# A change to a kernel

A Trainium2 kernel in Tile. Each change is traced through the code before it is run; then its result is given, and at the end why.

## The inputs

From the reference program:

~~~python
kernel_name = 'mk_seq_postln_d1_jaxref_r8_f9eae1'
_drawn_inputs = setup_inputs
def setup_inputs(seed: int=0):
    np.random.seed(seed)
    _w = jnp.asarray
    def _L0_attn_setup():
        import jax, jax.numpy as jnp
        import numpy as np
        import math
        B, S, HID = (2, 500, 128)
        H, W, STRIDE = (16, 64, 32)
        D = HID // H
        key = jax.random.key(seed)
        ks = jax.random.split(key, 10)
        std = 0.02
        inp = {'hidden_states': jax.random.normal(ks[0], (B, S, HID), dtype=jnp.float32), 'Wq': jax.random.normal(ks[1], (HID, HID), dtype=jnp.float32) * std, 'bq': jnp.zeros((HID,), dtype=jnp.float32), 'Wk': jax.random.normal(ks[2], (HID, HID), dtype=jnp.float32) * std, 'bk': jnp.zeros((HID,), dtype=jnp.float32), 'Wv': jax.random.normal(ks[3], (HID, HID), dtype=jnp.float32) * std, 'bv': jnp.zeros((HID,), dtype=jnp.float32), 'Wo': jax.random.normal(ks[4], (HID, HID), dtype=jnp.float32) * std, 'bo': jnp.zeros((HID,), dtype=jnp.float32), 'pos_bias': jax.random.normal(ks[5], (H, W, W), dtype=jnp.float32) * std}
        return inp
    _L0_attn_in = _L0_attn_setup()
    def _L0_ffn_setup():
        import jax, jax.numpy as jnp
        import numpy as np
        TOP_K = 2
        key = jax.random.key(seed)
        k0, k1, k2, k3, k4 = jax.random.split(key, 5)
        B, S, D, H, E = (4, 256, 128, 256, 8)
        x = jax.random.normal(k0, (B, S, D), dtype=jnp.float32)
        router_w = jax.random.normal(k1, (E, D), dtype=jnp.float32) * D ** (-0.5)
        w_gate = jax.random.normal(k2, (E, D, H), dtype=jnp.float32) * D ** (-0.5)
        w_up = jax.random.normal(k3, (E, D, H), dtype=jnp.float32) * D ** (-0.5)
        w_down = jax.random.normal(k4, (E, H, D), dtype=jnp.float32) * H ** (-0.5)
        return {'x': x, 'router_w': router_w, 'w_gate': w_gate, 'w_up': w_up, 'w_down': w_down}
    _L0_ffn_in = _L0_ffn_setup()
    _d = {'L0_attn_hidden_states': _L0_attn_in['hidden_states'], 'L0_attn_Wq': _L0_attn_in['Wq'], 'L0_attn_bq': _L0_attn_in['bq'], 'L0_attn_Wk': _L0_attn_in['Wk'], 'L0_attn_bk': _L0_attn_in['bk'], 'L0_attn_Wv': _L0_attn_in['Wv'], 'L0_attn_bv': _L0_attn_in['bv'], 'L0_attn_Wo': _L0_attn_in['Wo'], 'L0_attn_bo': _L0_attn_in['bo'], 'L0_attn_pos_bias': _L0_attn_in['pos_bias'], 'L0_ffn_router_w': _L0_ffn_in['router_w'], 'L0_ffn_w_gate': _L0_ffn_in['w_gate'], 'L0_ffn_w_up': _L0_ffn_in['w_up'], 'L0_ffn_w_down': _L0_ffn_in['w_down']}
    _x0 = _d['L0_attn_hidden_states']
    _d['L0_attn_hidden_states'] = jax.random.normal(jax.random.fold_in(jax.random.key(seed), 1), (32, 256, 128), dtype=_x0.dtype)
    del _x0
    return _d
def setup_inputs(seed=0):
    import zlib
    import numpy as np
    out = dict(_drawn_inputs(seed))
    spreads = {'L0_attn_bq': (0.0, 0.8),
     'L0_attn_bk': (0.0, 2.0),
     'L0_attn_bv': (0.0, 0.1),
     'L0_attn_bo': (0.0, 0.1)}
    factors = {'L0_attn_Wq': 7.716, 'L0_attn_Wk': 7.525, 'L0_attn_pos_bias': 26.638}
    for name, (base, spread) in spreads.items():
        noise = np.random.default_rng([zlib.crc32(name.encode()), seed]).standard_normal(out[name].shape)
        drawn = base * np.exp(spread * noise) if base else spread * noise
        out[name] = jnp.asarray(drawn.astype(out[name].dtype))
    for name, factor in factors.items():
        out[name] = (out[name] * factor).astype(out[name].dtype)
    return out
~~~

## The kernel

This version passes the check below. Parts that the changes do not touch are left out, as marked.

~~~python
from collections import defaultdict
from contextlib import ExitStack
import concourse.bass as bass
import concourse.tile as tile
from concourse import mybir
from concourse.masks import make_identity
F32 = mybir.dt.float32
F16 = mybir.dt.float16
I32 = mybir.dt.int32
U32 = mybir.dt.uint32
AF = mybir.ActivationFunctionType
ALU = mybir.AluOpType
AX = mybir.AxisListType
PSUM = bass.MemoryType.PSUM
DRAM = bass.MemoryType.DRAM
E = mybir.EngineType
EPS = 1e-5
T = 256
UP = 8.0
WUP = 64.0
RW = 130
KU = 4 * (8 * 1024 + 32)
class Rstd:
    def __init__(self, nc, sp, mv, eps, tables):
        self.nc, self.mv, self.tables, self.eps = nc, mv, tables, eps
        n = mv.shape[1]
        self.t = [sp.tile([128, n], F32, name=f"rs{i}") for i in range(4)]
        v, l, r, t = self.t
        nc.vector.tensor_scalar(v, mv[:, :, 1], EPS, None, ALU.add)
        if not tables:
            nc.vector.tensor_scalar(l.bitcast(I32), v.bitcast(I32), 1, None, ALU.logical_shift_right)
            nc.vector.tensor_scalar(r.bitcast(I32), l.bitcast(I32), -1, 0x5F3759DF, ALU.mult, ALU.add)
        nc.vector.tensor_scalar(v, v, -0.5, None, ALU.mult)
    def root(self):
        v, l, r, t = self.t
        if self.tables:
            self.nc.scalar.activation(l, self.mv[:, :, 1], AF.Ln, bias=self.eps)
            self.nc.scalar.activation(r, l, AF.Exp, scale=-0.5)
# ... lines 39 to 47 stand in the diff
class Moe:
    def __init__(self, ctx, tc, chunks, identF, router_w, w_gate, w_up, w_down):
        nc = tc.nc
        self.tc, self.nc, self.identF = tc, nc, identF
        self.NC = [512 * c for c in chunks]
        self.w_in = (w_gate, w_up, w_down)
        self.router_w = router_w
        self.CAP = max(self.NC) + T
        self.NI = [(2 * n + 8 * (T - 1)) // T for n in self.NC]
        cst = ctx.enter_context(tc.tile_pool(name="mcst", bufs=1))
        dp = ctx.enter_context(tc.tile_pool(name="mdram", bufs=1, space=DRAM))
        self.cst = cst
        self.xs = [dp.tile([8 * self.CAP + T, RW], F32, name=f"xs{c}") for c in range(2)]
        self.ys = [dp.tile([2 * NC, 128], F32, name=f"ys{c}") for c, NC in enumerate(self.NC)]
        self.w16 = dp.tile([8, 128, 1536], F16, name="w16")
        self.tab = {}
        self.st = {}
# ... lines 65 to 71 left out
        self.cnt = [cst.tile([128, NC // 128 + 1, 8], F32, name=f"cnt{c}") for c, NC in enumerate(self.NC)]
        self.ids = [cst.tile([128, NC // 128, 2], I32, name=f"ids{c}") for c, NC in enumerate(self.NC)]
# ... lines 74 to 77 left out
    def consts(self, mis):
# ... lines 79 to 85 left out
        nc.gpsimd.tensor_scalar(self.eoff, self.eoff, float(self.CAP), None, ALU.mult)
        for c in range(2):
            nc.gpsimd.tensor_copy(self.cnt[c][:, 0, :], self.eoff)
        for c, NC in enumerate(self.NC):
            nc.gpsimd.iota(self.ids[c].rearrange("p n c -> p c n"), [[NC, 2], [128, NC // 128]], base=0, channel_multiplier=1)
        nc.gpsimd.memset(self.pad, 0.0)
        nc.gpsimd.memset(self.pad[:, :, 128:129].bitcast(I32), 2 * max(self.NC))
# ... lines 93 to 95 left out
        nc.tensor.transpose(t[:, 0:8], self.rw, self.identF[0:8, 0:8])
        nc.vector.tensor_copy(self.rwT[:, 0:8], t[:, 0:8])
    def weights(self, e, sp):
        nc = self.nc
        w_gate, w_up, w_down = self.w_in
        wf = sp.tile([128, 3, 256], F32, name="wf", bufs=1)
# ... lines 102 to 104 left out
        wh = sp.tile([128, 3, 2, 256], F16, name="wh", bufs=1)
        def conv():
            nc.scalar.activation(wh[:, :, 0, :], wf, AF.Copy, scale=WUP)
            nc.vector.scalar_tensor_tensor(wh[:, :, 1, :], wf, WUP, wh[:, :, 0, :], ALU.mult, ALU.subtract)
        def put():
            nc.sync.dma_start(out=self.w16[e], in_=wh.rearrange("p a b c -> p (a b c)"))
        return conv, put
    def route1(self, d, sp, mis):
        nc = self.nc
        tp = mis()
        for i in range(4):
            nc.tensor.transpose(tp[:, 128 * i:128 * i + 128], d["xo"][:, i, 0, 0:128], self.identF)
        d["x1T"] = sp.tile([128, 512], F32, name="x1T", bufs=1)
        nc.scalar.copy(d["x1T"], tp)
    def route2(self, d, sp, mis):
# ... lines 120 to 123 left out
        d["lg"] = sp.tile([128, 128], F32, name="lg", bufs=1)
        nc.scalar.copy(d["lg"], lp[:, 0:128])
    def route3(self, d, sp, mis):
        nc, v = self.nc, self.nc.vector
        lp = mis()
        nc.tensor.transpose(lp[:, 0:128], d["lg"], self.identF)
        L = lp[:, 0:128].rearrange("p (i e) -> p i e", e=32)[:, :, 0:8]
        m = d["rm"] = sp.tile([128, 2, 4], F32, name="rm")
# ... lines 132 to 137 left out
        for c in range(2):
            v.tensor_reduce(m[:, c], src, AX.X, ALU.max)
            v.tensor_tensor(k, src, m[:, c].unsqueeze(2).broadcast_to([128, 4, 8]), ALU.is_equal)
            v.tensor_tensor(k, k, pr, ALU.mult)
            v.tensor_reduce(km, k, AX.X, ALU.max)
            v.tensor_tensor(oh[:, c], pr, km.unsqueeze(2).broadcast_to([128, 4, 8]), ALU.is_equal)
            if c == 0:
                v.scalar_tensor_tensor(L2, oh[:, 0], -3.0e38, L, ALU.mult, ALU.add)
                src = L2
        d["M"] = sp.tile([128, 4, 8], F16, name="rM")
        v.tensor_tensor(d["M"], oh[:, 0], oh[:, 1], ALU.add)
    def route4(self, d, sp, mis):
        nc = self.nc
        rp = d["rp"] = mis()
        Mf = d["M"].rearrange("p i e -> p (i e)")
        nc.tensor.matmul(rp[:, 0:32], self.tri, Mf, start=True, stop=True, skip_group_check=True)
# ... lines 154 to 162 stand in the diff
        cnt = self.cnt[ch]
        for i in range(4):
            v.tensor_tensor(cnt[:, t0 + i + 1, :], cnt[:, t0 + i, :], rp[:, 32 + 8 * i:40 + 8 * i], ALU.add)
        R = sp.tile([128, 4, 8], F32, name="rR")
        v.tensor_tensor(R, rp[:, 0:32].rearrange("p (i e) -> p i e", e=8), cnt[:, t0:t0 + 4, :], ALU.add)
        v.tensor_tensor(oh, oh, R.unsqueeze(1).broadcast_to([128, 2, 4, 8]), ALU.mult)
        pf = sp.tile([128, 2, 4], F32, name="rpf")
        v.tensor_reduce(pf, oh, AX.X, ALU.add)
        d["pi"] = sp.tile([128, 2, 4], I32, name="rpi")
        v.tensor_copy(d["pi"], pf)
        ex = d["rex"]
        g = sp.tile([128, 2, 4], F32, name="rg")
        if d["tables"]:
            v.tensor_scalar(ex, ex, 1.0, None, ALU.add)
            v.reciprocal(g, ex)
        else:
            v.tensor_scalar(g, ex, 0.5, 0.5, ALU.mult, ALU.add)
        gs = sp.tile([128, 4], F32, name="rgs")
# ... lines 181 to 187 stand in the diff
        for c in range(2):
            ins = self.nc.gpsimd.indirect_dma_start(
                out=self.xs[ch], out_offset=bass.IndirectOffsetOnAxis(d["pi"][:, c, i:i + 1].bitcast(U32), 0),
                in_=d["xo"][:, i, c, :], in_offset=None)
            self.apart(ins, f"xs{ch}")
    def table(self, ch, sp):
        nc = self.nc
        v = nc.vector
        NI = self.NI[ch]
        last = self.cnt[ch][:, self.NC[ch] // 128, :]
        li = sp.tile([128, 8], I32, name="tli", bufs=1)
        v.tensor_copy(li, last)
        n = sp.tile([128, 8], F32, name="tn", bufs=1)
        v.tensor_tensor(n, last, self.eoff, ALU.subtract)
        MG = 12582912.0
        c = sp.tile([128, 8], F32, name="tcnt", bufs=1)
        v.tensor_scalar(c, n, 1.0 / T, (T - 1) / (2.0 * T), ALU.mult, ALU.add)
        v.tensor_scalar(c, c, MG, None, ALU.add)
        v.tensor_scalar(c, c, MG, None, ALU.subtract)
        C = sp.tile([128, 8], F32, name="tC", bufs=1)
        v.tensor_copy(C[:, 0:1], c[:, 0:1])
        for e in range(1, 8):
            v.tensor_tensor(C[:, e:e + 1], C[:, e - 1:e], c[:, e:e + 1], ALU.add)
        w = sp.tile([128, 8], F32, name="tw", bufs=1)
        v.tensor_scalar(w, c, -float(T), float(self.CAP), ALU.mult, ALU.add)
        it = sp.tile([128, NI], F32, name="ti", bufs=1)
        nc.gpsimd.iota(it, [[1, NI]], base=0, channel_multiplier=0, allow_small_or_imprecise_dtypes=True)
        mk = sp.tile([128, NI, 8], F32, name="tmk", bufs=1)
        v.tensor_tensor(mk, C.unsqueeze(1).broadcast_to([128, NI, 8]), it.unsqueeze(2).broadcast_to([128, NI, 8]), ALU.is_le)
        ef = sp.tile([128, NI], F32, name="tef", bufs=1)
        v.tensor_reduce(ef, mk, AX.X, ALU.add)
        v.tensor_tensor(mk, mk, w.unsqueeze(1).broadcast_to([128, NI, 8]), ALU.mult)
        bf = sp.tile([128, NI], F32, name="tbf", bufs=1)
        v.tensor_reduce(bf, mk, AX.X, ALU.add)
        v.scalar_tensor_tensor(bf, it, float(T), bf, ALU.mult, ALU.add)
        tab = self.tab[ch] = sp.tile([128, (NI + 1) // 2 * 2, 2], I32, name=f"ttab{ch}", bufs=1)
        v.memset(tab, 0)
        v.tensor_scalar(tab[:, 0:NI, 0], bf, float(8 * self.CAP), None, ALU.min)
        v.tensor_scalar(tab[:, 0:NI, 1], ef, 7.0, None, ALU.min)
        for h in range(2):
            rs = nc.values_load_multi_w_load_instructions(li[0:1, 4 * h:4 * h + 4], engines=(E.Pool,), min_val=0, max_val=8 * self.CAP)[1]
            for r in rs:
                self.apart(nc.gpsimd.dma_start(out=self.xs[ch][bass.ds(r, T)].rearrange("(p i) c -> p i c", p=128), in_=self.pad), f"xs{ch}")
    def load(self, ch, i):
        nc = self.nc
        if i % 2 == 0:
            r = nc.values_load_multi_w_load_instructions(
                self.tab[ch][0:1, i:i + 2, :].rearrange("o i c -> o (i c)"), engines=(E.SP,), min_val=0, max_val=8 * self.CAP)[1]
            self.regs[i] = (r[0], r[1].with_bounds(min_val=0, max_val=7))
            self.regs[i + 1] = (r[2], r[3].with_bounds(min_val=0, max_val=7))
        rb, re = self.regs.pop(i)
        xg, w = self.ring()
        nc.sync.dma_start(out=xg, in_=self.xs[ch][bass.ds(rb, T)].rearrange("(p i) c -> p i c", p=128))
        nc.sync.dma_start(out=w.rearrange("p a b c -> p (a b c)"), in_=self.w16[bass.ds(re, 1)].rearrange("o p c -> p (o c)"))
        self.st[ch, i] = dict(xg=xg, w=w)
    def xpose(self, ch, i):
        nc, d = self.nc, self.st[ch, i]
        tp = self.mis()
# ... lines 246 to 254 stand in the diff
        gu = []
        for a in range(2):
            g = self.big(a, i)
            for f in range(2):
                for k, (hw, hx) in enumerate(((0, 0), (0, 1), (1, 0))):
# ... lines 260 to 273 stand in the diff
        yp = d["yp"] = self.ypool(i)
        for c in range(2):
            n = 0
            for f in range(2):
                for hx, hw in ((0, 0), (0, 1), (1, 0)):
                    nc.tensor.matmul(yp[:, 128 * c:128 * c + 128], hh[:, hx, 256 * f + 128 * c:256 * f + 128 * c + 128], w[:, 2, hw, 128 * f:128 * f + 128],
                                     start=(c == 0 and n == 0), stop=(n == 5), skip_group_check=True)
                    n += 1
    def put(self, ch, i):
# ... lines 283 to 324 stand in the diff
    den=(10, 1), rden=(10, 3), rmul=(12, -1), merge=(12, 5), aload=(-18, 5),
    smax0=(-14, 4), smax1=(-13, 4), smax2=(-12, 4), smax3=(-11, 4), smax4=(-10, 4), smax5=(-9, 4), smax6=(-8, 4),
    mput=(-7, 5), mget=(-5, 6), kload=(-8, 7),
# ... lines 328 to 343 stand in the diff
    NS = 4
    scale = 8.0 ** -0.5
    cst = ctx.enter_context(tc.tile_pool(name="acst", bufs=1))
    dpool = ctx.enter_context(tc.tile_pool(name="adram", bufs=1, space=DRAM))
    sp = ctx.enter_context(tc.tile_pool(name="sp", bufs=2))
    qxp = ctx.enter_context(tc.tile_pool(name="qxp", bufs=3))
    ptp = ctx.enter_context(tc.tile_pool(name="ptp", bufs=2))
    psp = ctx.enter_context(tc.tile_pool(name="psp", bufs=1))
    pam = ctx.enter_context(tc.tile_pool(name="pam", bufs=3, space=PSUM))
    pb = ctx.enter_context(tc.tile_pool(name="pb", bufs=3, space=PSUM))
    pv = ctx.enter_context(tc.tile_pool(name="pv", bufs=1, space=PSUM))
    w_sb = {nm: cst.tile([128, 128], F32, name=f"w{nm}") for nm in ("q", "k", "v", "o")}
# ... lines 356 to 359 left out
    epst = cst.tile([128, 1], F32, name="epst")
# ... lines 361 to 366 left out
    kbf = [cst.tile([128, 4096], F16, name=f"kbd{i}") for i in range(3)]
    kbt = [t[0:100].rearrange("p (u j h k) -> p u j h k", u=4, j=8, h=4) for t in kbf]
    kaf = [cst.tile([128, 8192], F16, name=f"ka{i}") for i in range(2)]
    ka = [t[0:96].rearrange("p (u a j h k) -> p u a j h k", u=4, a=2, j=8, h=4) for t in kaf]
    xgs = [cst.tile([128, 2, RW], F32, name=f"xg{i}") for i in range(8)]
    qa = [cst.tile([96, 4, 7, 64], F16, name=f"qa{i}") for i in range(2)]
    vbd = [cst.tile([128, 16, 4, 4, 8], F32, name=f"vbd{i}") for i in range(2)]
# ... lines 374 to 376 left out
    st = defaultdict(dict)
    CH = chunks(NP)
# ... lines 379 to 393 left out
    def const0():
        nc.vector.memset(kz, 0.0)
        for nm, w in (("k", Wk), ("q", Wq)):
            nc.sync.dma_start(out=w_sb[nm], in_=w)
        for i, b_ in enumerate((bq, bk, bv)):
            nc.sync.dma_start(out=cb[:, i:i + 1], in_=b_.rearrange("(p o) -> p o", o=1))
        for i in range(2):
            nc.sync.dma_start(out=bf[64 * i:64 * i + 64], in_=pos_bias.rearrange("h q k -> q h k"))
        kzero(0)
        wsplit("k", UP)
        wsplit("q", UP * scale)
        nc.vector.tensor_scalar(bqs, cb[:, 0:1], UP * scale, None, ALU.mult)
        nc.vector.tensor_scalar(bks, cb[:, 1:2], UP, None, ALU.mult)
        nc.vector.memset(epst, EPS)
        for i in range(2):
            nc.vector.tensor_copy(i2[64 * i:64 * i + 64], identF[64 * i:64 * i + 64, 64 * i:64 * i + 64])
# ... lines 410 to 412 left out
        nc.vector.tensor_copy(oh[96:100], identF[96:100, 96:100].unsqueeze(2).broadcast_to([4, 4, 32]))
        for t in vbd:
            nc.gpsimd.memset(t, 0.0)
    def const1():
        nc.scalar.activation(bh, bf, AF.Copy, scale=UP * UP)
        nc.vector.tensor_copy(bhl[0:64], bh[0:64])
        nc.vector.scalar_tensor_tensor(bhl[64:128], bf[64:128], UP * UP, bh[64:128], ALU.mult, ALU.subtract)
        for i, t in enumerate(ka):
            for u in range(4):
                copy = ((nc.vector.tensor_copy, nc.scalar.copy), (nc.gpsimd.tensor_copy, nc.scalar.copy))[i][u % 2]
                for par in range(2):
                    n = 4 - par
                    for s in range(2):
                        dst = t[0:64, u, par, par + s:par + s + 2 * n - 1:2]
                        copy(dst, bhl[0:64, 4 * u:4 * u + 4, 32 * s:32 * s + 32].unsqueeze(1).broadcast_to([64, n, 4, 32]))
    def wsplit(nm, f):
        t = w_hl[nm]
        nc.vector.tensor_scalar(w_sb[nm], w_sb[nm], f, None, ALU.mult)
        nc.vector.tensor_copy(t[:, 0], w_sb[nm])
        nc.vector.tensor_tensor(t[:, 1], w_sb[nm], t[:, 0], ALU.subtract)
    def kones(i):
        nc.sync.dma_start(out=kbf[i][96:100].rearrange("p (j c) -> p j c", c=128),
                          in_=oh[96:100].rearrange("p h k -> p (h k)").unsqueeze(1).broadcast_to([4, 32, 128]))
    def wvo():
        for nm, w in (("v", Wv), ("o", Wo)):
            nc.sync.dma_start(out=w_sb[nm], in_=w)
        wsplit("v", UP)
    def const2():
        nc.sync.dma_start(out=bor, in_=bo.rearrange("(o n) -> o n", o=1).broadcast_to([128, 128]))
# ... lines 442 to 450 left out
    def const3():
# ... lines 452 to 454 left out
        nc.vector.tensor_tensor(rb, rp[:, 0:128], bor, ALU.add)
        moe.consts(mis)
    LATE = 2
    def xload(p):
        d = st[p]
        d["xt"] = sp.tile([128, 4, 128], F32, name="xt", bufs=1)
        nc.sync.dma_start(out=d["xt"], in_=x[2 * p:2 * p + 2].rearrange("b (c t) d -> t (b c) d", t=128))
    def xpose(p):
        d = st[p]
        tp = mis()
        for i in range(4):
            nc.tensor.transpose(tp[:, 128 * i:128 * i + 128], d["xt"][:, i, :], identF)
        d["xp"] = tp
    def xhigh(p):
        d = st[p]
        d["xh"] = sp.tile([128, 512], F16, name="xh")
        nc.scalar.copy(d["xh"], d["xp"])
    def xlow(p):
        d = st[p]
        d["xl"] = sp.tile([128, 512], F16, name="xl")
        nc.vector.tensor_tensor(d["xl"], d["xp"], d["xh"], ALU.subtract)
    def proj(t, nm, d):
        for i, (hw, x_) in enumerate(((0, "xh"), (1, "xh"), (0, "xl"))):
# ... lines 478 to 482 left out
    def khigh(p):
        d = st[p]
        d["kh"] = sp.tile([128, 512], F16, name="kh", bufs=1)
        nc.scalar.activation(d["kh"], d["kp"], AF.Identity, bias=bks)
    def klow(p):
        d = st[p]
        d["kl"] = sp.tile([128, 512], F16, name="kl", bufs=1)
        nc.vector.scalar_tensor_tensor(d["kl"], d["kp"], bks, d["kh"], ALU.add, ALU.subtract)
    def kput(p, b):
        d = st[p]
        for hl, t in enumerate((d["kh"], d["kl"])):
# ... lines 494 to 500 left out
    def qwin(p, b):
        qp = st[p]["qp"]
        return bass.AP(tensor=qp.tensor, offset=qp.offset + 256 * b, ap=[list(qp.ap[0]), [32, 7], [1, 64]])
    def qhigh(p, b):
        d = st[p]
        d["qh", b] = sp.tile([128, 448], F16, name=f"qh{b}", bufs=1)
        nc.scalar.activation(d["qh", b].rearrange("p (w q) -> p w q", q=64), qwin(p, b), AF.Identity, bias=bqs)
    def qlow(p, b):
        d = st[p]
        d["ql", b] = sp.tile([128, 448], F16, name=f"ql{b}", bufs=1)
        v = [d[k, b].rearrange("p (w q) -> p w q", q=64) for k in ("qh", "ql")]
        nc.vector.scalar_tensor_tensor(v[1], qwin(p, b), bqs, v[0], ALU.add, ALU.subtract)
# ... lines 513 to 515 left out
    def vproj(p):
        d = st[p]
        t = d["vp"] = mis()
        for i in range(4):
            for k, (x_, hw) in enumerate((("xh", 0), ("xh", 1), ("xl", 0))):
                nc.tensor.matmul(t[:, 128 * i:128 * i + 128], d[x_][:, 128 * i:128 * i + 128], w_hl["v"][:, hw],
                                 start=(i == 0 and k == 0), stop=(k == 2), skip_group_check=True)
    def vcopy(p, h):
        d = st[p]
        t, v = d["vp"], vbd[p % 2]
        for jj in range(4):
            o = v[32 * h:32 * h + 32].rearrange("p (i jj) u h d -> p i jj u h d", jj=4)[:, :, jj, :, h, :]
            i_ = t[32 * jj:32 * jj + 32].rearrange("p (i u h d) -> p i u h d", i=4, u=4, h=4)[:, :, :, h, :]
            nc.scalar.activation(o, i_, AF.Copy, scale=1.0 / UP)
# ... lines 530 to 552 left out
    def mput(n):
        d = st["b", n]
        t = mis()
        nc.tensor.transpose(t[0:56, 0:128], d["m"].rearrange("p h c -> p (h c)"), identF)
        mt = d["mt"] = sp.tile([56, 128], F16, name="mt")
        nc.scalar.copy(mt, t[0:56, 0:128])
# ... lines 559 to 569 left out
    def scores(n, half, u):
# ... lines 571 to 575 left out
        for ty in range(2):
# ... lines 577 to 579 left out
            o = bass.AP(tensor=t.tensor, offset=t.offset + 64 * first, ap=[list(t.ap[0]), [128, m], [1, 64]])
# ... lines 581 to 586 left out
        nc.scalar.activation(d["pt"][:, u, 448 * half:448 * half + 448], t[:, 0:448], AF.Exp, scale=1.0 / (UP * UP))
    def num(n, j):
# ... lines 589 to 594 left out
        v = vbd[(n // 2) % 2].rearrange("p j u h d -> p j (u h d)")
# ... lines 596 to 598 left out
    def padd(n, u, eng):
        d = st["b", n]
        if "ps" not in d:
            d["ps"] = psp.tile([128, 4, 448], F32, name="ps")
        src = d["pt"][:, u, :].rearrange("p (w t q) -> p w t q", t=2, q=64)
        eng.tensor_tensor(d["ps"][:, u].rearrange("p (w q) -> p w q", q=64), src[:, :, 0, :], src[:, :, 1, :], ALU.add)
    def den(n):
# ... lines 606 to 608 left out
        for u in range(4):
            nc.tensor.matmul(d["den"][32 * u:32 * u + 32, 0:448], ones, d["ps"][:, u], start=True, stop=True, skip_group_check=True)
    def rden(n):
# ... lines 612 to 614 left out
        nc.scalar.activation(d["rd"], d["rd"], AF.Exp, scale=-1.0)
    def rmul(n):
        d = st["b", n]
        d["r"] = sp.tile([128, 7, 64], F32, name="r")
        nc.vector.tensor_tensor(d["r"].rearrange("p w q -> p (w q)"), d["num"][:, 0:448], d["rd"], ALU.mult)
    def merge(n):
# ... lines 621 to 627 left out
        nc.gpsimd.tensor_tensor(c[:, 0:3, 1, :], even[:, 0:3, 32:64], odd[:, :, 0:32], ALU.add)
        nc.gpsimd.tensor_tensor(c[:, 1:4, 0, :], even[:, 1:4, 0:32], odd[:, :, 32:64], ALU.add)
        nc.gpsimd.tensor_tensor(cx[:, 192:224], cx[:, 192:224], r[:, 6, 0:32], ALU.add)
        nc.gpsimd.tensor_copy(cx[:, 0:32], r[:, 0, 0:32])
        nc.gpsimd.tensor_copy(cx[:, 224:256], r[:, 6, 32:64])
        nc.gpsimd.tensor_tensor(cx, cx, cinv, ALU.mult)
    def rload(p):
# ... lines 635 to 637 left out
    def radd(p):
        nc.gpsimd.tensor_tensor(st[p]["xr"], st[p]["xr"], rb.unsqueeze(1).broadcast_to([128, 4, 128]), ALU.add)
    def oproj(p):
# ... lines 641 to 646 left out
        nc.vector.tensor_tensor(y, t, y, ALU.add)
    def stats(p):
        d = st[p]
        mv = sp.tile([128, 4, 2], F32, name="mv")
        for i in range(4):
            bs = sp.tile([128, 6], F32, name="bs")
            nc.vector.bn_stats(bs, d["xr"][:, i, :])
            nc.vector.bn_aggr(mv[:, i, :], bs)
        d["rs"] = Rstd(nc, sp, mv, epst, p < NP - LATE)
    def norm(p):
        d = st[p]
        r, nb = d["rs"].finish()
        xo = d["xo"] = sp.tile([128, 4, 2, RW], F32, name="xo")
        for i in range(4):
            nc.scalar.activation(xo[:, i, 0, 0:128], d["xr"][:, i, :], AF.Identity, bias=nb[:, i:i + 1], scale=r[:, i:i + 1])
# ... lines 662 to 669 stand in the diff
    at(-40, 0, xload, 0)
    at(-40, 1, const0)
    at(-20, 9, const1)
    at(-18, 9, wvo)
    at(-17, 9, kzero, 1)
    for i in range(3):
        at(-11 + 4 * i, 5, kones, i)
    at(-12, 9, kzero, 2)
    at(-12, 9, kzero, 3)
    at(-8, 9, const2)
    at(3, 9, const3)
    def bat(name, n, base, f, *args):
        o, pr = OFF[name]
        at(FIRST.get((name, n), base + o), pr, f, *args)
    for n in range(NB):
        s0 = 8 * n
        for k in range(8):
            at(s0 + k, 0, scores, n, k // 4, k % 4)
# ... lines 688 to 701 left out
    for p in range(NP):
        s0 = 16 * p
        d = st[p]
        d["tables"] = p < NP - LATE
        if p:
            bat("xload", p, s0, xload, p)
        bat("xpose", p, s0, xpose, p)
# ... lines 709 to 713 left out
        bat("qproj", p, s0, qproj, p)
        for b in range(2):
            bat(f"kput{b}", p, s0, kput, p, b)
            bat(f"qhigh{b}", p, s0, qhigh, p, b)
            bat(f"qlow{b}", p, s0, qlow, p, b)
            bat(f"qput{b}", p, s0, qput, p, b)
        bat("vproj", p, s0, vproj, p)
        for h in range(4):
            bat(f"vcopy{h}", p, s0, vcopy, p, h)
        bat("rload", p, s0, rload, p)
        bat("radd", p, s0, radd, p)
        bat("oproj", p, s0, oproj, p)
        bat("stats", p, s0, stats, p)
# ... lines 727 to 733 stand in the diff
        bat("route4", p, s0, moe.route4, d, sp, mis)
        ch = int(p >= CH[0])
        pc = p - CH[0] * ch
        bat("route5", p, s0, moe.route5, d, ch, 4 * pc, sp)
        for i in range(4):
            bat(f"scat{i}", p, s0, moe.route6, d, ch, i)
        if pc == CH[ch] - 1:
            bat("table", p, s0, moe.table, ch, sp)
    put = {}
    def wconv(e, k):
        if k == 0:
            put[e] = moe.weights(e, sp)
        else:
            put[e][k - 1]()
    span = max(8 * NB // 10, 4)
    for e in range(8):
        for k in range(3):
            at(4 + e * span + k * 2, 9, wconv, e, k)
    rings = [0, 0]
    pts = []
# ... lines 754 to 776 stand in the diff
    at(S0 - 3, 10, lambda: pts.extend(ptp.tile([128, 4, 896], F32, name="pt") for _ in range(2)))
# ... lines 778 to 794 stand in the diff
def body(tc, x, Wq, bq, Wk, bk, Wv, bv, Wo, bo, pos_bias, router_w, w_gate, w_up, w_down, out):
    nc = tc.nc
# ... lines 797 to 810 stand in the diff
    import numpy as np
    import concourse.bacc as bacc
    from concourse.bass_utils import run_bass_kernel_spmd
    nc = bacc.Bacc("TRN2", target_bir_lowering=False, num_devices=1)
    arrays, args = {}, []
    for name in _INS:
        a = np.ascontiguousarray(inputs[name])
        arrays[f"in_{name}"] = a
        args.append(nc.dram_tensor(f"in_{name}", a.shape, mybir.dt.from_np(a.dtype), kind="ExternalInput").ap())
    shape = tuple(inputs["L0_attn_hidden_states"].shape)
    out = nc.dram_tensor("out_0", shape, F32, kind="ExternalOutput").ap()
    with tile.TileContext(nc) as tc:
# ... lines 823 to 825 left out
~~~

## The check

Each version is built for the chip and then run in the instruction-level simulator with its race detector on. The run must end, and the outputs must be finite and agree with the reference within bounds. A version can fail by a data race, a semaphore race, a deadlock, NaN or inf, wrong values, a read of memory that it has not written, or a refusal by the build. The simulator fills memory that was never written with NaN and refuses most reads of bytes that still belong to an earlier tile. Tile gives a tile its slot at its first write; tiles of one tag take their slots in the order in which the code first writes them, while other ready work may be reordered; a deadlock over slots is found when the kernel is built.

## Change 1, to the kernel above

~~~diff
--- before.py
+++ after.py
@@ -39,9 +39,12 @@
     def finish(self):
         v, l, r, t = self.t
         nc = self.nc
-        for _ in range(1 if self.tables else 3):
+        n = 1 if self.tables else 3
+        for k in range(n):
             nc.vector.tensor_tensor(t, r, r, ALU.mult)
             nc.vector.tensor_tensor(t, t, v, ALU.mult)
+            if k == n - 1:
+                nc.vector.tensor_scalar(r, r, 0.5, None, ALU.mult)
             nc.vector.scalar_tensor_tensor(r, t, 1.5, r, ALU.add, ALU.mult)
         nc.vector.scalar_tensor_tensor(l, self.mv[:, :, 0], -1.0, r, ALU.mult, ALU.mult)
         return r, l
@@ -154,9 +157,9 @@
         nc.tensor.matmul(rp[:, 32:64], self.ones, Mf, start=False, stop=True, skip_group_check=True)
         d["rex"] = sp.tile([128, 2, 4], F32, name="rex")
         if d["tables"]:
-            nc.scalar.activation(d["rex"], d["rm"], AF.Exp, scale=-1.0)
+            nc.scalar.activation(d["rex"], d["rm"], AF.Exp, scale=-2.0)
         else:
-            nc.scalar.activation(d["rex"], d["rm"], AF.Tanh, scale=0.5)
+            nc.scalar.activation(d["rex"], d["rm"], AF.Tanh, scale=1.0)
     def route5(self, d, ch, t0, sp):
         nc, v = self.nc, self.nc.vector
         rp, oh = d["rp"], d["oh"]
@@ -181,7 +184,7 @@
         v.scalar_tensor_tensor(gs, g[:, 0], 1e-10, g[:, 1], ALU.add, ALU.add)
         v.reciprocal(gs, gs)
         xo = d["xo"]
-        v.tensor_scalar(gs, gs, WUP ** -2, None, ALU.mult)
+        v.tensor_scalar(gs, gs, 2.0 * WUP ** -2, None, ALU.mult)
         v.tensor_tensor(xo[:, :, :, 129].rearrange("p i c -> p c i"), g, gs.unsqueeze(1).broadcast_to([128, 2, 4]), ALU.mult)
         v.tensor_copy(xo[:, :, :, 128].bitcast(I32), self.ids[ch][:, t0:t0 + 4, :])
     def route6(self, d, ch, i):
@@ -246,9 +249,13 @@
         for c in range(2):
             nc.tensor.transpose(tp[:, 128 * c:128 * c + 128], d["xg"][:, c, 0:128], self.identF)
         d.update(self.work(i))
-        xh = d["xh"]
-        nc.scalar.copy(xh[:, 0], tp[:, 0:256])
-        nc.vector.tensor_tensor(xh[:, 1], tp[:, 0:256], xh[:, 0], ALU.subtract)
+        d["tp"] = tp[:, 0:256]
+    def xhi(self, ch, i):
+        d = self.st[ch, i]
+        self.nc.scalar.copy(d["xh"][:, 0], d["tp"])
+    def xlo(self, ch, i):
+        d = self.st[ch, i]
+        self.nc.vector.tensor_tensor(d["xh"][:, 1], d["tp"], d["xh"][:, 0], ALU.subtract)
     def up(self, ch, i):
         nc, d = self.nc, self.st[ch, i]
         w, xh = d["w"], d["xh"]
@@ -260,14 +267,19 @@
                     nc.tensor.matmul(g[:, 256 * f:256 * f + 256], w[:, a, hw, 128 * f:128 * f + 128], xh[:, hx],
                                      start=(f == 0 and k == 0), stop=(k == 2), skip_group_check=True)
             gu.append(g)
-        s = d["s"]
-        nc.scalar.activation(s, gu[0], AF.Silu, scale=1.0 / WUP)
-        nc.vector.tensor_tensor(s, s, gu[1], ALU.mult)
-    def split(self, ch, i):
-        nc, d = self.nc, self.st[ch, i]
-        hh = d["hh"]
-        nc.scalar.copy(hh[:, 0], d["s"])
-        nc.vector.tensor_tensor(hh[:, 1], d["s"], hh[:, 0], ALU.subtract)
+        d["gu"] = gu
+    def silu(self, ch, i):
+        d = self.st[ch, i]
+        self.nc.scalar.activation(d["s"], d["gu"][0], AF.Silu, scale=2.0 / WUP)
+    def mul(self, ch, i):
+        d = self.st[ch, i]
+        self.nc.vector.tensor_tensor(d["s"], d["s"], d["gu"][1], ALU.mult)
+    def hhi(self, ch, i):
+        d = self.st[ch, i]
+        self.nc.scalar.copy(d["hh"][:, 0], d["s"])
+    def hlo(self, ch, i):
+        d = self.st[ch, i]
+        self.nc.vector.tensor_tensor(d["hh"][:, 1], d["s"], d["hh"][:, 0], ALU.subtract)
     def down(self, ch, i):
         nc, d = self.nc, self.st[ch, i]
         w, hh = d["w"], d["hh"]
@@ -283,42 +295,75 @@
         nc, d = self.nc, self.st.pop((ch, i))
         y = d["y"]
         for c in range(2):
-            nc.scalar.activation(y[:, c, :], d["yp"][:, 128 * c:128 * c + 128], AF.Copy, scale=d["xg"][:, c, 129:130])
+            nc.vector.scalar_tensor_tensor(y[:, c, :], d["yp"][:, 128 * c:128 * c + 128], d["xg"][:, c, 129:130], d["xg"][:, c, 0:128], ALU.mult, ALU.add)
         for c in range(2):
             ins = nc.gpsimd.indirect_dma_start(
                 out=self.ys[ch], out_offset=bass.IndirectOffsetOnAxis(d["xg"][:, c, 128:129].bitcast(U32), 0),
                 in_=y[:, c, :], in_offset=None, bounds_check=2 * self.NC[ch] - 1, oob_is_err=False)
             self.apart(ins, f"ys{ch}")
-    def fload(self, p, x1):
+    def fload(self, p):
         nc = self.nc
         ch = int(p >= self.NC[0] // 512)
         o = 512 * p - self.NC[0] * ch
-        view = lambda d, o: d[o:o + 512].rearrange("(i t) d -> t i d", t=128)
-        d = self.st["f", p] = self.fring()
-        nc.sync.dma_start(out=d["a"], in_=view(x1, 512 * p))
+        d = self.st["f", p] = dict(b=self.fring())
         for c in range(2):
-            nc.sync.dma_start(out=d["b"][:, c], in_=view(self.ys[ch], c * self.NC[ch] + o))
-    def fadd(self, p):
+            nc.sync.dma_start(out=d["b"][:, c], in_=self.ys[ch][c * self.NC[ch] + o:c * self.NC[ch] + o + 512].rearrange("(i t) d -> t i d", t=128))
+        d["z"], d["a"] = d["b"][:, 0], d["b"][:, 1]
+    def fadd(self, p, eng):
         d = self.st["f", p]
-        self.nc.gpsimd.tensor_tensor(d["z"], d["b"][:, 0], d["b"][:, 1], ALU.add)
-    def fstats(self, p, sp, eps):
+        eng.tensor_tensor(d["z"], d["z"], d["a"], ALU.add)
+    def fstat(self, p, i, sp):
         nc, d = self.nc, self.st["f", p]
-        nc.vector.tensor_tensor(d["z"], d["z"], d["a"], ALU.add)
-        mv = sp.tile([128, 4, 2], F32, name="mv")
-        for i in range(4):
-            bs = sp.tile([128, 6], F32, name="bs")
-            nc.vector.bn_stats(bs, d["z"][:, i, :])
-            nc.vector.bn_aggr(mv[:, i, :], bs)
-        d["rs"] = Rstd(nc, sp, mv, eps, False)
+        mv = d["mv"]
+        bs = sp.tile([128, 6], F32, name="bs")
+        nc.vector.bn_stats(bs, d["z"][:, i, :])
+        nc.vector.bn_aggr(mv[:, i, :], bs)
+    def fapply(self, p, i, eng):
+        nc, d = self.nc, self.st["f", p]
+        r, nb = d["r"][:, i:i + 1], d["nb"][:, i:i + 1]
+        if eng == "v":
+            nc.vector.tensor_scalar(d["a"][:, i, :], d["z"][:, i, :], r, nb, ALU.mult, ALU.add)
+        elif eng == "p":
+            nc.gpsimd.tensor_scalar(d["a"][:, i, :], d["z"][:, i, :], r, nb, ALU.mult, ALU.add)
+        else:
+            nc.scalar.activation(d["a"][:, i, :], d["z"][:, i, :], AF.Identity, bias=nb, scale=r)
     def fput(self, p, out):
-        nc, d = self.nc, self.st.pop(("f", p))
-        r, nb = d["rs"].finish()
-        for i in range(4):
-            if i % 2:
-                nc.vector.tensor_scalar(d["a"][:, i, :], d["z"][:, i, :], r[:, i:i + 1], nb[:, i:i + 1], ALU.mult, ALU.add)
-            else:
-                nc.scalar.activation(d["a"][:, i, :], d["z"][:, i, :], AF.Identity, bias=nb[:, i:i + 1], scale=r[:, i:i + 1])
-        nc.sync.dma_start(out=out[512 * p:512 * p + 512].rearrange("(i t) d -> t i d", t=128), in_=d["a"])
+        d = self.st.pop(("f", p))
+        self.nc.sync.dma_start(out=out[512 * p:512 * p + 512].rearrange("(i t) d -> t i d", t=128), in_=d["a"])
+    def fsteps(self, ps, sp, eps, out):
+        st, n = self.st, len(ps)
+        steps = []
+        def begin():
+            mv = sp.tile([128, 4 * n, 2], F32, name=f"fmv{n}", bufs=4)
+            t = [sp.tile([128, 4 * n], F32, name=f"frs{n}{i}", bufs=4) for i in range(4)]
+            for k, p in enumerate(ps):
+                st["f", p].update(mv=mv[:, 4 * k:4 * k + 4], r=t[2][:, 4 * k:4 * k + 4], nb=t[1][:, 4 * k:4 * k + 4])
+            st["fg", ps[0]] = mv, t
+        for p in ps:
+            steps.append(("load", lambda p=p: self.fload(p)))
+        for p in ps:
+            steps.append(("add", lambda p=p: self.fadd(p, (self.nc.gpsimd, self.nc.vector)[p % 2 if p >= self.NC[0] // 512 else 0])))
+        steps.append(("begin", begin))
+        for p in ps:
+            for i in range(4):
+                steps.append(("stat", lambda p=p, i=i: self.fstat(p, i, sp)))
+        V = self.nc.vector
+        fs = [lambda mv, v, l, r, t: V.tensor_scalar(v, mv[:, :, 1], EPS, None, ALU.add),
+              lambda mv, v, l, r, t: V.tensor_scalar(l.bitcast(I32), v.bitcast(I32), 1, None, ALU.logical_shift_right),
+              lambda mv, v, l, r, t: V.tensor_scalar(r.bitcast(I32), l.bitcast(I32), -1, 0x5F3759DF, ALU.mult, ALU.add),
+              lambda mv, v, l, r, t: V.tensor_scalar(v, v, -0.5, None, ALU.mult)]
+        for _ in range(3):
+            fs += [lambda mv, v, l, r, t: V.tensor_tensor(t, r, r, ALU.mult),
+                   lambda mv, v, l, r, t: V.tensor_tensor(t, t, v, ALU.mult),
+                   lambda mv, v, l, r, t: V.scalar_tensor_tensor(r, t, 1.5, r, ALU.add, ALU.mult)]
+        fs.append(lambda mv, v, l, r, t: V.scalar_tensor_tensor(l, mv[:, :, 0], -1.0, r, ALU.mult, ALU.mult))
+        for f in fs:
+            steps.append(("root", lambda f=f: f(st["fg", ps[0]][0], *st["fg", ps[0]][1])))
+        for p in ps:
+            for i in range(4):
+                steps.append(("apply", lambda p=p, i=i: self.fapply(p, i, FENG[int(p >= self.NC[0] // 512)][i])))
+            steps.append(("put", lambda p=p: self.fput(p, out)))
+        return steps
 OFF = dict(
     num0=(5, 2), num1=(6, 2), num2=(7, 2), num3=(8, 2), num4=(9, 2), num5=(10, 2), num6=(11, 2), num7=(11, 2),
     padd0=(5, 2), padd1=(6, 2), padd2=(7, 2), padd3=(8, 2),
@@ -328,16 +373,18 @@
     xload=(-32, 6), xpose=(-28, 6), xhigh=(-28, 6), xlow=(-28, 6), kproj=(-26, 6), khigh=(-26, 6), klow=(-26, 6), kput0=(-26, 7), kput1=(-26, 7),
     qproj=(-24, 6), qhigh0=(-24, 6), qhigh1=(-24, 6), qlow0=(-23, 6), qlow1=(-23, 6), qput0=(-23, 7), qput1=(-23, 7),
     vproj=(-10, 6), vcopy0=(-9, 6), vcopy1=(-8, 6), vcopy2=(-7, 6), vcopy3=(-6, 6),
-    rload=(14, 8), radd=(19, 8), oproj=(27, 6), stats=(28, 6), root=(29, 6), norm=(30, 6), xdup=(31, 6), xput=(33, 6),
+    rload=(14, 8), radd=(19, 8), oproj=(27, 6), stats=(28, 6), root=(29, 6), norm=(30, 6), xdup=(31, 6),
     route1=(33, 6), route2=(35, 6), route3=(37, 6), route4=(40, 6), route5=(41, 6),
     scat0=(42, 7), scat1=(43, 7), scat2=(44, 7), scat3=(45, 7), table=(46, 7))
 PPOOL = (0, 1)
-MOFF = dict(load=(-6, 20), split=(-1, 21), mxpose=(-3, 22), up=(-2, 23), down=(0, 24), put=(1, 25), f0=(4, 25))
+MOFF = dict(load=(-6, 20), hhi=(-1, 21), hlo=(-1, 21), mxpose=(-3, 22), xhi=(-3, 22), xlo=(-3, 22), up=(-2, 23), silu=(-2, 23), mul=(-2, 23), down=(0, 24), put=(1, 25),
+            f0=(4, 25), f1=(4, 10), fg=(2, 2), fstep=(100, 50), fpr=(22, 26))
+FENG = ("aaaa", "avav")
 def chunks(NP):
     a = (5 * NP + 4) // 8
     return a, NP - a
 FIRST = {("kput1", 0): -16, ("qput1", 0): -16}
-def attention(ctx, tc, x, Wq, bq, Wk, bk, Wv, bv, Wo, bo, pos_bias, x1, identF, moe, out):
+def attention(ctx, tc, x, Wq, bq, Wk, bk, Wv, bv, Wo, bo, pos_bias, identF, moe, out):
     nc = tc.nc
     NB = x.shape[0]
     NP = NB // 2
@@ -662,8 +709,6 @@
     def xdup(p):
         xo = st[p]["xo"]
         nc.vector.tensor_copy(xo[:, :, 1, 0:128], xo[:, :, 0, 0:128])
-    def xput(p):
-        nc.sync.dma_start(out=x1[512 * p:512 * p + 512].rearrange("(i t) d -> t i d", t=128), in_=st[p]["xo"][:, :, 0, 0:128])
     plan = defaultdict(list)
     def at(slot, prio, f, *args):
         plan[slot].append((prio, len(plan[slot]), f, args))
@@ -727,7 +772,6 @@
         bat("root", p, s0, lambda d: d["rs"].root(), d)
         bat("norm", p, s0, norm, p)
         bat("xdup", p, s0, xdup, p)
-        bat("xput", p, s0, xput, p)
         bat("route1", p, s0, moe.route1, d, sp, mis)
         bat("route2", p, s0, moe.route2, d, sp, mis)
         bat("route3", p, s0, moe.route3, d, sp, mis)
@@ -754,23 +798,24 @@
     def ring():
         k = rings[0] % 8
         rings[0] += 1
-        f = kaf[k // 4][:, 2048 * (k % 4):2048 * (k % 4) + 2048]
-        return xgs[k], f[:, 0:1536].rearrange("p (a b c) -> p a b c", a=3, b=2)
+        f = kaf[k // 4][:, 1536 * (k % 4):1536 * (k % 4) + 1536]
+        return xgs[k], f.rearrange("p (a b c) -> p a b c", a=3, b=2)
     def work(i):
         f = pts[i % 4 // 2].rearrange("p u c -> p (u c)")[:, 1536 * (i % 2):1536 * (i % 2) + 1536]
         return dict(xh=f[:, 0:256].bitcast(F16).rearrange("p (a b) -> p a b", a=2), s=f[:, 256:768],
                     hh=f[:, 768:1280].bitcast(F16).rearrange("p (a b) -> p a b", a=2),
                     y=f[:, 1280:1536].rearrange("p (a b) -> p a b", a=2))
+    piece = [t.bitcast(F32)[:, 1024 * i:1024 * i + 1024] for t in kbf for i in range(2)]
+    piece += [t.rearrange("p j u h d -> p (j u h d)")[:, 1024 * i:1024 * i + 1024] for t in vbd for i in range(2)]
+    piece += [t.bitcast(F32)[:, 3072:4096] for t in kaf]
     def fring():
-        k = rings[1] % 3 if rings[1] < CH[0] else rings[1] % 7
+        k = rings[1] % 12
         rings[1] += 1
-        f = kbf[k].bitcast(F32) if k < 3 else kaf[(k - 3) // 2].bitcast(F32)[:, 2048 * ((k - 3) % 2):2048 * ((k - 3) % 2) + 2048]
-        return dict(a=f[:, 0:512].rearrange("p (i d) -> p i d", i=4), b=f[:, 512:1536].rearrange("p (c i d) -> p c i d", c=2, i=4),
-                    z=f[:, 1536:2048].rearrange("p (i d) -> p i d", i=4))
+        return piece[k].rearrange("p (c i d) -> p c i d", c=2, i=4)
     moe.mis, moe.work, moe.ring, moe.fring = mis, work, ring, fring
     moe.big = lambda a, i: pb.tile([128, 512], F32, name="sc") if a == 0 else pv.tile([128, 512], F32, name=("num", "den")[i % 2])
     moe.ypool = lambda i: mis()
-    S0 = 8 * NB + 6
+    S0 = max(8 * NB + 6, 16 * (CH[0] - 1) + OFF["table"][0] + 9)
     NI = moe.NI
     S1 = max(S0 + NI[0], 16 * (NP - 1) + OFF["table"][0] + 9)
     at(S0 - 3, 10, nc.scalar.preload_act_table_set, "silu_and_others")
@@ -778,17 +823,21 @@
     for ch in range(2):
         for i in range(NI[ch]):
             s = (S0, S1)[ch] + i
-            for k, f in (("load", moe.load), ("split", moe.split), ("mxpose", moe.xpose), ("up", moe.up), ("down", moe.down), ("put", moe.put)):
+            for k, f in (("load", moe.load), ("hhi", moe.hhi), ("hlo", moe.hlo), ("mxpose", moe.xpose), ("xhi", moe.xhi), ("xlo", moe.xlo), ("up", moe.up),
+                         ("silu", moe.silu), ("mul", moe.mul), ("down", moe.down), ("put", moe.put)):
                 at(s + MOFF[k][0], MOFF[k][1], f, ch, i)
-    for p in range(NP):
-        if p < CH[0]:
-            s = S1 + MOFF["f0"][0] + p * MOFF["f0"][1] // 10
-        else:
-            s = S1 + NI[1] + 4 + (p - CH[0])
-        at(s, 30, moe.fload, p, x1)
-        at(s + 2, 30, moe.fadd, p)
-        at(s + 3, 30, moe.fstats, p, sp, epst)
-        at(s + 4, 30, moe.fput, p, out)
+    for ch, FS, step in ((0, S1 + MOFF["f0"][0], MOFF["f0"][1] / 10), (1, S1 + NI[1] + MOFF["f1"][0], MOFF["f1"][1] / 10)):
+        G = MOFF["fg"][ch]
+        p1 = sum(CH[:ch + 1])
+        for q, p in enumerate(range(p1 - CH[ch], p1, G)):
+            t = FS + q * step * G
+            last = "load"
+            for name, f in moe.fsteps(list(range(p, min(p + G, p1))), sp, epst, out):
+                if name != last:
+                    t += {"add": 2, "begin": 1, "root": .01, "put": .01}.get(name, .2)
+                    last = name
+                at(int(t), MOFF["fpr"][ch] + t % 1, f)
+                t += MOFF["fstep"][ch] / 100 * {"load": 1, "add": 1, "begin": 0, "stat": .5, "root": .33, "apply": .4, "put": 0}[name]
     for s in sorted(plan):
         for prio, _, f, args in sorted(plan[s], key=lambda a: a[:2]):
             f(*args)
@@ -797,14 +846,12 @@
     NB = x.shape[0]
     with ExitStack() as ctx, tc.manual_schedule(engines={E.PE, E.Activation, E.DVE, E.SP}):
         base = ctx.enter_context(tc.tile_pool(name="base", bufs=1))
-        dp = ctx.enter_context(tc.tile_pool(name="bdram", bufs=1, space=DRAM))
         nc.scalar.preload_act_table_set("natural_log_exp_and_others")
         identF = base.tile([128, 128], F32, name="identF")
         make_identity(nc, identF)
-        x1 = dp.tile([NB * 256, 128], F32, name="x1")
         CH = chunks(NB // 2)
         moe = Moe(ctx, tc, CH, identF, router_w, w_gate, w_up, w_down)
-        attention(ctx, tc, x, Wq, bq, Wk, bk, Wv, bv, Wo, bo, pos_bias, x1, identF, moe, out.rearrange("b t d -> (b t) d"))
+        attention(ctx, tc, x, Wq, bq, Wk, bk, Wv, bv, Wo, bo, pos_bias, identF, moe, out.rearrange("b t d -> (b t) d"))
 _INS = ["L0_attn_hidden_states", "L0_attn_Wq", "L0_attn_bq", "L0_attn_Wk", "L0_attn_bk", "L0_attn_Wv", "L0_attn_bv",
         "L0_attn_Wo", "L0_attn_bo", "L0_attn_pos_bias", "L0_ffn_router_w", "L0_ffn_w_gate", "L0_ffn_w_up", "L0_ffn_w_down"]
 def kernel(**inputs):
~~~

### Trace

1. The hunks, in order.
 - `Rstd.finish`: halves `r` inside the last Newton step.
 - `route4`, `route5`: `Exp` scale -2.0, `Tanh` scale 1.0, gate factor `2.0 * WUP ** -2`.
 - `xpose` is split into `xpose`/`xhi`/`xlo`; `up` into `up`/`silu`/`mul`; `split` into `hhi`/`hlo`. `Silu` scale becomes `2.0 / WUP`.
 - `put`: VectorE computes `yp * gate + xg[:, c, 0:128]` into `y`.
 - The `f*` functions: `x1` is no longer loaded, `z`/`a` are halves of one piece, and new tags `fmv2`, `frs20`..`frs23` have bufs 4.
 - Offsets: `xput` goes; `MOFF` is changed and `FENG` is new.
 - `ring` takes stride 1536; `fring` takes 12 pieces from `kbf`, `vbd`, `kaf`; `S0` gains a max.
 - The final loop places `fsteps`; the DRAM tile `x1` goes.

2. Does halving keep the layer norm? On the last trip `t = -0.5*v*r*r` is computed from the full `r`, then `r` becomes `r/2`, then `(t+1.5)*(r/2)` is half the rstd. `l = -mean*r` is also half. `norm` therefore writes x1/2. With tables there is one trip, k=0=n-1; without, k=2 is the last. The multiply sits between the read of old `r` in `t` and its last use, and all four are VectorE instructions on tracked tiles.

3. Is each later use of x1/2 matched? Logits are linear in `xo`, so `m` is half: exp(-2·m/2)=exp(-m) and tanh(m/2) with scale 1.0 both give the old value. Top-2 selection is by order; a positive power-of-two factor keeps it (lines 132 to 137, which build `pr`, are left out). `gu[0]` is WUP·g/2, and 2/WUP restores g. `gu[1]` is WUP·u/2, so `s` is half the old value and `yp` is WUP²·y/2. The gate carries 2/WUP², which restores y. All factors cancel.

4. Is the residual counted once? Each token has two rows, `ids` = token and NC+token, with the same `xo` data because `xdup` fills copy 1. Each `y` row is gate·expert + x1/2, so `z + a` is x1 + both experts. The gate multiplies only `yp` in `(yp * scalar) + xg`. Pad rows have x = 0, and their index 2·max(NC) exceeds 2·NC[ch]-1, so they are not stored. The sum equals the old `z + a`.

5. Operands of the new `put`: `yp` is the only PSUM tensor, `xg` is SBUF fp32, and the scalar is an SBUF [128,1]. The Trainium skill's PSUM page allows one PSUM tensor input per VectorE instruction, and pointer scalars do not count. All start at partition 0. `fadd` on GpSimd touches SBUF pieces only. Legal.

6. Order within the pipeline. At slot s for tile i: mxpose, xhi, xlo at s-3 (prio 22, insertion order); up, silu, mul at s-2 (23); hhi, hlo at s-1 (21); down at s; put at s+1. `d.update(self.work(i))` runs in `xpose`, before `xhi`. `pts` is filled at S0-3 prio 10, before the first mxpose at the same slot with prio 22. `work` has 4 slots: `xh` of i+4 is written at s+1, long after up(i) at s-2. `s` of i+4 is written at s+2, after down(i). `y` of i+4 comes at s+5, with a tracked wait on the scatter's read. Producers all precede consumers.

7. Can PSUM tiles now be held too long? `tp` is read by xhi and xlo before the next allocation in plan order. `gu` is read by silu and mul in up's slot. `yp` still lives from down to put one slot later, as a VectorE read now. At slot 280 `rp` of pair 15 is live with `yp` of the previous tile; `tp` is released before the next `yp`. Even if the slot wanted were that of the previous `yp`, its release needs only VectorE, whose earlier work does not need the new `down`. `mis` itself is among the left-out lines. No cycle appears.

8. Real numbers. NB=32, NP=16, CH=(10,6), NC=(5120,3072), NI=(47,31). S0=max(262, 144+46+9=199)=262. S1=max(309, 240+55=295)=309. Table 0 is at 190 and table 1 at 286; the first loads are at 256 and 303. The last `smax` slot is 248-8=240, so `kaf` is free of attention writes and reads in plan order. Both tables precede their loads.

9. Do `ring` and `fring` overlap? Ring slices end at 4·1536=6144 fp16. The `kaf` pieces are fp32 3072:4096, that is fp16 6144:8192. They are disjoint. `kbf` gives 2048 fp32 as 2 pieces each; `vbd` has 16·4·4·8=2048, again 2 each: 6+4+2=12. The last attention reads of `vbd` are at slot 248+11=259, before the first fload at 313. A ring slot returns after 8 loads, at i+2, after put(i) at i+1. This holds.

10. When is a piece reused? Channel 0 groups of two begin at 313, 318, 323, 328, 333. One runs: loads t, t+1; adds t+4, t+5; begin t+7; stats from t+7.2; 14 root steps from t+11.21; applies from about t+16; last put near t+19.5. Channel 1 starts at 309+31+1=341, then 343, 345. Pieces 10, 11 are first used there. At 343 pieces 0, 1 return, put by about 333; at 345 pieces 2, 3 return, put by about 338. No piece is overwritten before its store in plan order, and the tiles are tracked.

11. Do floads follow the scatters? put(0,46) is at 262+46+1=309, fload 0 at 313. put(1,30) is at 340, the first channel 1 fload at 341. All writers of `ys` stand earlier in the plan. The body of `apart` is left out, but each scatter is still handed the same key, and the reader is still a plain DMA of the tracked DRAM tile.

12. Group tiles. `begin` precedes stats, and stats write all 8 columns of `mv` before the first root step. The lambda arguments `(mv, v, l, r, t)` match `t[0]`..`t[3]`; `r=t[2]`, `nb=t[1]` match. `mv` lives about 9 slots and groups start every 5, so 2 of 4 buffers are in use; channel 1 starts every 2 slots and `mv` lives about 4.5. `z` is read and `a` written in `fapply`, after the add consumed `a`. Time and priority `fpr + t % 1` sort in the same order as t. Growth is 256+512 bytes per partition, small.

13. Removed `xput` and `x1`: no remaining line names `x1`, and both call and signature drop it. Removing a reader of `xo` cannot release it early, since `route6` still reads it by tracked DMA. Activation functions after the preload at 259 are Silu, Copy, Identity and Tanh. The last Exp of a `tables` pair is at 208+40=248, and attention's last is at 258.

14. Forecast: a pass. The riskiest new access is the channel 1 `fload` only one slot after the last scatter, closed by plan order 340 before 341 on the tracked `ys` tile. Next is the `kaf` tail piece, closed by 4·1536=6144. The left-out `apart` and `mis` leave some doubt.

Verdict before the run: it passes the check (chance of passing: 88 in 100).

### Result

The version passed the check.

## Why change 1 passed

A near version deadlocked:

~~~text
DeadlockException: Deadlock detected!
Tile fmv2_14841 (needed by I-14850, InstBNStatsAggregate from kernel.py::321) is waiting for a slot of tag 'fmv2' (without tag= or offset=, a tile's tag is its name) of pool 'sp' (bufs=2); all of that tag's slots are held by fmv2_14756, fmv2_14794.
If the tiles on a line above must be live at the same time, raise bufs= for their tag or give some of them another tag.
  line 877, in kernel: with tile.TileContext(nc) as tc:
~~~

From that version to this one (the hunks that bear on the fault; 13 others are left out):

~~~diff
--- before.py
+++ after.py
@@ -332,19 +331,17 @@
         d = self.st.pop(("f", p))
         self.nc.sync.dma_start(out=out[512 * p:512 * p + 512].rearrange("(i t) d -> t i d", t=128), in_=d["a"])
-    def fsteps(self, ps, sp, eps, out, x1):
+    def fsteps(self, ps, sp, eps, out):
         st, n = self.st, len(ps)
         steps = []
         def begin():
-            mv = sp.tile([128, 4 * n, 2], F32, name=f"fmv{n}")
-            t = [sp.tile([128, 4 * n], F32, name=f"frs{n}{i}") for i in range(4)]
+            mv = sp.tile([128, 4 * n, 2], F32, name=f"fmv{n}", bufs=4)
+            t = [sp.tile([128, 4 * n], F32, name=f"frs{n}{i}", bufs=4) for i in range(4)]
             for k, p in enumerate(ps):
                 st["f", p].update(mv=mv[:, 4 * k:4 * k + 4], r=t[2][:, 4 * k:4 * k + 4], nb=t[1][:, 4 * k:4 * k + 4])
             st["fg", ps[0]] = mv, t
         for p in ps:
-            steps.append(("load", lambda p=p: self.fload(p, x1)))
+            steps.append(("load", lambda p=p: self.fload(p)))
         for p in ps:
-            steps.append(("add", lambda p=p: self.fadd(p)))
-        for p in ps:
-            steps.append(("add2", lambda p=p: self.fadd2(p)))
+            steps.append(("add", lambda p=p: self.fadd(p, (self.nc.gpsimd, self.nc.vector)[p % 2 if p >= self.NC[0] // 512 else 0])))
         steps.append(("begin", begin))
         for p in ps:
@@ -383,10 +380,10 @@
 MOFF = dict(load=(-6, 20), hhi=(-1, 21), hlo=(-1, 21), mxpose=(-3, 22), xhi=(-3, 22), xlo=(-3, 22), up=(-2, 23), silu=(-2, 23), mul=(-2, 23), down=(0, 24), put=(1, 25),
             f0=(4, 25), f1=(4, 10), fg=(2, 2), fstep=(100, 50), fpr=(22, 26))
-FENG = ("asas".replace("s", "v"), "avap")
+FENG = ("aaaa", "avav")
 def chunks(NP):
     a = (5 * NP + 4) // 8
     return a, NP - a
 FIRST = {("kput1", 0): -16, ("qput1", 0): -16}
-def attention(ctx, tc, x, Wq, bq, Wk, bk, Wv, bv, Wo, bo, pos_bias, x1, identF, moe, out):
+def attention(ctx, tc, x, Wq, bq, Wk, bk, Wv, bv, Wo, bo, pos_bias, identF, moe, out):
     nc = tc.nc
     NB = x.shape[0]
@@ -839,10 +833,10 @@
             t = FS + q * step * G
             last = "load"
-            for name, f in moe.fsteps(list(range(p, min(p + G, p1))), sp, epst, out, x1):
+            for name, f in moe.fsteps(list(range(p, min(p + G, p1))), sp, epst, out):
                 if name != last:
-                    t += {"add": 2, "add2": 1, "root": .01, "put": .01}.get(name, .2)
+                    t += {"add": 2, "begin": 1, "root": .01, "put": .01}.get(name, .2)
                     last = name
                 at(int(t), MOFF["fpr"][ch] + t % 1, f)
-                t += MOFF["fstep"][ch] / 100 * {"load": 1, "add": 1, "add2": 1, "begin": 0, "stat": .5, "root": .33, "apply": .4, "put": 0}[name]
+                t += MOFF["fstep"][ch] / 100 * {"load": 1, "add": 1, "begin": 0, "stat": .5, "root": .33, "apply": .4, "put": 0}[name]
     for s in sorted(plan):
         for prio, _, f, args in sorted(plan[s], key=lambda a: a[:2]):
~~~

The deciding place is tag `fmv2`. VectorE is under `manual_schedule`, so a `bn_aggr` that needs a slot blocks every later VectorE instruction, including the one that would free that slot.

In channel 1, NB=32 gives 6 pairs, so three groups of two, starting at 344, 346 and 348. In this version the first group writes `mv` from 349.2. Its last read, the final root step `l, mv[:, :, 0], -1.0, r`, is placed near 353.36. The third group's stats begin at 353.2, so three `fmv2` tiles must be live. `bufs=4` on `mv` covers them.

The near version had no `bufs=` there and took the pool's 2. Its extra `add2` stage moved both points by the same amount: third group's stats at 354.4, first group's last read near 354.56. The message shows this: an `InstBNStatsAggregate` waits for `fmv2_14841`, with `fmv2_14756` and `fmv2_14794` holding both slots. The removed `add2` stage does not shorten the overlap, so the buffer count is the protection. This version with 2 buffers was not run.

The deciding rule, from the message and the check's slot rule, is that a tag needs as many slots as tiles live in plan order where an in-order engine both takes and frees the slot. The halving of x1 is balanced by the scales -2.0, 1.0, `2.0 / WUP` and `2.0 * WUP ** -2`.

On a chip. No chip run of this version is shown, and a pass in the simulator leaves that open.

The trace in hindsight. The forecast was right. Step 12 came to the deciding place, with a start every 2 slots and a life of about 4.5, but never stated that three tiles are live at once.

Step 10 is false in "channel 1 starts at 309+31+1=341, then 343, 345": `f1=(4, 10)` gives 309+31+4=344, then 346 and 348. Step 11 repeats it in "the first channel 1 fload at 341", which is 344. Step 14 repeats it in "only one slot after the last scatter" and "340 before 341": the gap is four slots, 340 before 344. The ordering conclusions survive.

Steps 3, 7 and 11 left lines open: `pr`, `mis` and `apart`. The pass settles these for the build and simulator.

To carry over. When per-group tiles are allocated in a hand-ordered pipeline, compare the distance from a tile's first write to its last read with the group interval, and check that the tag has a buffer for every group live at once, above all where an in-order engine both takes and frees the slot.
